# A change to a kernel

A Trainium2 kernel in Tile for eight cores. Each change is traced through the code before it is run; then its result is given, and at the end why.

## The inputs

From the reference program:

~~~python
kernel_name = 'mk_early_fusion_d1_tok_img1024_r4_c20d71'
~~~

The reference program's inputs, by name, type and shape, before any split over the cores:

~~~text
x: bfloat16 [64, 3, 112, 112]
txt: bfloat16 [64, 32, 256]
L0_tok_W1: bfloat16 [768, 256]
L0_tok_b1: bfloat16 [256]
L0_tok_W2: bfloat16 [256, 256]
L0_tok_b2: bfloat16 [256]
L0_attn_w_attn: bfloat16 [768, 256]
L0_attn_w_proj: bfloat16 [256, 256]
L0_ffn_ln1_w: bfloat16 [256]
L0_ffn_ln1_b: bfloat16 [256]
L0_ffn_ln2_w: bfloat16 [256]
L0_ffn_ln2_b: bfloat16 [256]
L0_ffn_attn_gate_w: bfloat16 [256, 8]
L0_ffn_q_w: bfloat16 [8, 256, 128]
L0_ffn_q_b: bfloat16 [8, 128]
L0_ffn_k_w: bfloat16 [256, 128]
L0_ffn_k_b: bfloat16 [128]
L0_ffn_v_w: bfloat16 [256, 128]
L0_ffn_v_b: bfloat16 [128]
L0_ffn_o_w: bfloat16 [8, 128, 256]
L0_ffn_o_b: bfloat16 [8, 256]
L0_ffn_rel_table: bfloat16 [129, 128]
L0_ffn_ff_gate_w: bfloat16 [256, 16]
L0_ffn_ff_w1: bfloat16 [16, 256, 128]
L0_ffn_ff_b1: bfloat16 [16, 128]
L0_ffn_ff_w2: bfloat16 [16, 128, 256]
L0_ffn_ff_b2: bfloat16 [16, 256]
~~~

## The kernel

This version passes the check below.

~~~python
import math
import concourse.bass as bass
import concourse.tile as tile
from concourse import mybir
from concourse.masks import make_identity
BF = mybir.dt.bfloat16
F32 = mybir.dt.float32
AF = mybir.ActivationFunctionType
ALU = mybir.AluOpType
AX = mybir.AxisListType
NI = 8
T = 81
NT = NI * T
D = 256
P = 108
NTILE = NT // P
EPS = 1e-5
SHIFT = 80.0
ACT_E = (0, 1, 2, 3, 6, 9, 12)
EORD = tuple(range(16))
LAG = 2
GRP = (((0, 3),), ((0, 2), (2, 1)))
def input_shard_spec():
    return {
        "x": (("core_a", "core_b", "hbm"), None, None, None),
        "txt": (("core_a", "core_b", "hbm"), None, None),
    }
def kernel(tc: tile.TileContext, ins: dict, outs: list) -> None:
    nc = tc.nc
    out = outs[0]
    W = {k: v for k, v in ins.items()}
    with (
        tc.tile_pool(name="const", bufs=1) as cp,
        tc.tile_pool(name="work", bufs=2) as wp,
        tc.tile_pool(name="ps2", bufs=2, space=bass.MemoryType.PSUM) as pp2,
        tc.tile_pool(name="ps1", bufs=4, space=bass.MemoryType.PSUM) as pp1,
    ):
        ecm = tc.tile_pool(name="early", bufs=1)
        ep = ecm.__enter__()
        def ps_pair(dt=F32):
            return pp2.tile([128, 2, 512], F32, name="pair")
        def ps_one(shape, dt=F32):
            return pp1.tile(shape, dt, name="one")
        xs = ep.tile([112, 3, 8, 112], BF, name="xs")
        xap = ins["x"][:, :, :, :].rearrange("b c (gq py) w -> b gq c (py w)", py=8)
        for c in range(3):
            nc.sync.dma_start(out=xs[:, c].rearrange("p a w -> p (a w)"), in_=xap[:, :, c, :])
        w1 = ep.tile([128, 6, D], BF, name="w1")
        nc.scalar.dma_start(out=w1[:], in_=W["L0_tok_W1"][:, :].rearrange("(kc p) d -> p kc d", p=128))
        warm = ep.tile([128, 512], BF, name="warm")
        nc.vector.memset(warm[:], 0.0)
        ident = cp.tile([128, 128], BF, name="ident")
        make_identity(nc, ident[:])
        wps = ps_one([128, 512])
        for k in range(12):
            nc.tensor.matmul(wps[:], warm[:, 0:128], warm[:], start=True, stop=True)
        nc.scalar.preload_act_table_set("silu_and_others")
        vrow = ep.tile([36, 128], BF, name="vrow")
        o = 0
        VOFF = {}
        for nm, n in (("L0_tok_b1", 2), ("L0_ffn_ln1_w", 2), ("L0_ffn_ln1_b", 2), ("L0_ffn_ln2_w", 2),
                      ("L0_ffn_ln2_b", 2), ("L0_ffn_q_b", 8), ("L0_ffn_k_b", 1), ("L0_ffn_v_b", 1), ("L0_ffn_ff_b1", 16)):
            VOFF[nm] = (o, n)
            o += n
        def load_vec(eng, nm):
            o, n = VOFF[nm]
            a = W[nm]
            eng.dma_start(out=vrow[o:o + n, :], in_=a[:, :] if len(a.shape) == 2 else a[:].rearrange("(n p) -> n p", p=128))
        load_vec(nc.scalar, "L0_tok_b1")
        w2 = ep.tile([128, 2, D], BF, name="w2")
        nc.scalar.dma_start(out=w2[:], in_=W["L0_tok_W2"][:, :].rearrange("(kc p) d -> p kc d", p=128))
        wa = ep.tile([128, 6, D], BF, name="wa")
        nc.sync.dma_start(out=wa[:], in_=W["L0_attn_w_attn"][:, :].rearrange("(oc p) c -> p oc c", p=128))
        txt = ep.tile([128, 2, D], BF, name="txt")
        nc.sync.dma_start(out=txt[:], in_=ins["txt"][:, :, :].rearrange("(a b) t d -> (b t) a d", a=2))
        b2 = ep.tile([1, D], BF, name="b2")
        nc.scalar.dma_start(out=b2[:], in_=W["L0_tok_b2"][:].rearrange("(o d) -> o d", o=1))
        wpn = ep.tile([128, 2, D], BF, name="wpn")
        nc.sync.dma_start(out=wpn[:], in_=W["L0_attn_w_proj"][:, :].rearrange("(oc p) c -> p oc c", p=128))
        for nm in VOFF:
            if nm != "L0_tok_b1":
                load_vec(nc.gpsimd, nm)
        kw = cp.tile([128, 2, 128], BF, name="kw")
        nc.sync.dma_start(out=kw[:], in_=W["L0_ffn_k_w"][:, :].rearrange("(c p) h -> p c h", p=128))
        vw = cp.tile([128, 2, 128], BF, name="vw")
        nc.sync.dma_start(out=vw[:], in_=W["L0_ffn_v_w"][:, :].rearrange("(c p) h -> p c h", p=128))
        rt = ep.tile([128, 2, 128], BF, name="rt")
        nc.sync.dma_start(out=rt[:, 0, :], in_=W["L0_ffn_rel_table"][0:128, :])
        nc.sync.dma_start(out=rt[0:1, 1, :], in_=W["L0_ffn_rel_table"][128:129, :])
        agw = cp.tile([128, 2, 8], BF, name="agw")
        nc.sync.dma_start(out=agw[:], in_=W["L0_ffn_attn_gate_w"][:, :].rearrange("(c p) h -> p c h", p=128))
        qw = cp.tile([128, 8, 2, 128], BF, name="qw")
        nc.sync.dma_start(out=qw[:].rearrange("p e c h -> p (e c) h"), in_=W["L0_ffn_q_w"][:, :, :].rearrange("e (c p) h -> p (e c) h", p=128))
        ow = cp.tile([128, 8, D], BF, name="ow")
        nc.sync.dma_start(out=ow[:], in_=W["L0_ffn_o_w"][:, :, :].rearrange("e h d -> h e d"))
        ob = cp.tile([8, D], BF, name="ob")
        nc.sync.dma_start(out=ob[:], in_=W["L0_ffn_o_b"][:, :])
        fgw = cp.tile([128, 2, 16], BF, name="fgw")
        nc.sync.dma_start(out=fgw[:], in_=W["L0_ffn_ff_gate_w"][:, :].rearrange("(c p) h -> p c h", p=128))
        fb2 = cp.tile([16, D], BF, name="fb2")
        nc.sync.dma_start(out=fb2[:], in_=W["L0_ffn_ff_b2"][:, :])
        fw1 = cp.tile([128, 16, 2, 128], BF, name="fw1")
        nc.sync.dma_start(out=fw1[:].rearrange("p e c h -> p (e c) h"), in_=W["L0_ffn_ff_w1"][:, :, :].rearrange("e (c p) h -> p (e c) h", p=128))
        fw2 = cp.tile([128, 16, D], BF, name="fw2")
        nc.sync.dma_start(out=fw2[:], in_=W["L0_ffn_ff_w2"][:, :, :].rearrange("e h d -> h e d"))
        eps_t = cp.tile([128, 1], F32, name="eps_t")
        nc.vector.memset(eps_t[:], EPS)
        shift_t = cp.tile([128, 1], F32, name="shift_t")
        nc.vector.memset(shift_t[:], -SHIFT)
        ones = cp.tile([128, 1], BF, name="ones")
        nc.vector.memset(ones[:], 1.0)
        pm = cp.tile([128, 2], F32, name="pm")
        nc.vector.reduce_sum(
            pm[:].rearrange("p (a o) -> p a o", o=1),
            ident[:].rearrange("p (b a r) -> p a b r", a=2, r=16), axis=AX.XY)
        Sel = ep.tile([128, 4 * T], BF, name="Sel")
        nc.vector.memset(Sel[:], 0.0)
        for i in range(4):
            nc.vector.tensor_copy(Sel[32 * i:32 * i + 32, i * T + 49:(i + 1) * T], ident[32 * i:32 * i + 32, 32 * i:32 * i + 32])
        imask = ep.tile([1, 4, T], BF, name="imask")
        nc.vector.memset(imask[:], 1.0)
        nc.vector.memset(imask[:, :, 49:], 0.0)
        nc.vector.tensor_scalar_mul(pm[:], pm[:], 0.25)
        E = cp.tile([T, 16, T], BF, name="E")
        dk = ep.tile([T, T], F32, name="dk")
        nc.gpsimd.iota(dk[:], pattern=[[-1, T]], base=0, channel_multiplier=1, allow_small_or_imprecise_dtypes=True)
        dkm = ep.tile([T, T], F32, name="dkm")
        nc.gpsimd.tensor_scalar_min(dkm[:], dk[:], 0.0)
        c01 = ep.tile([T, T], BF, name="c01")
        nc.gpsimd.memset(c01[:], 1.0)
        nc.gpsimd.affine_select(out=c01[:], in_=c01[:], pattern=[[1, T]], compare_op=ALU.is_ge, fill=0.0, base=0, channel_multiplier=-1)
        HORD = []
        for r in range(4):
            for m in range(2):
                for par in range(2):
                    HORD.append(8 * m + 2 * r + par)
        pT = ep.tile([128, 3, 2, 392], BF, name="pT")
        xr = ep.tile([112, 3, 7, 8, 16], BF, name="xr")
        for c in range(3):
            nc.vector.tensor_copy(xr[:, c], xs[:, c].rearrange("p py (gw px) -> p gw py px", gw=7))
            tp = ps_one([128, 7, 112], BF)
            for gw in range(7):
                nc.tensor.transpose(tp[:, gw, :], xr[:, c, gw, :, :].rearrange("p a b -> p (a b)"), ident[:112, :112])
            eng = nc.scalar.copy if c == 1 else nc.vector.tensor_copy
            eng(pT[:, c].rearrange("p f (gw q) -> p f gw q", gw=7), tp[:].rearrange("p gw (q f) -> p f gw q", f=2))
        vT = cp.tile([128, 36], F32, name="vT")
        tp = ps_one([128, 36], BF)
        nc.tensor.transpose(tp[:], vrow[:], ident[:36, :36])
        nc.vector.tensor_copy(vT[:], tp[:])
        def vec(nm, i=0):
            return vT[:, VOFF[nm][0] + i:VOFF[nm][0] + i + 1]
        sT = ep.tile([128, 2, NI, T], BF, name="sT")
        nc.gpsimd.memset(sT[:, :, :, 49:], 0.0)
        for dh in range(2):
            ps = ps_one([128, 392])
            for kc in range(6):
                nc.tensor.matmul(ps[:], w1[:, kc, dh * 128:(dh + 1) * 128], pT[:, kc // 2, kc % 2, :], start=(kc == 0), stop=(kc == 5))
            for b in range(0, NI, 4):
                last = nc.scalar.activation(
                    sT[:, dh, b:b + 4, 0:49].rearrange("p b (gh gw) -> p b gh gw", gw=7),
                    ps[:].rearrange("p (gw b gh) -> p b gh gw", gw=7, b=8)[:, b:b + 4],
                    AF.Silu, bias=vec("L0_tok_b1", dh),
                )
        with tc.issue_after(last.ins):
            tload = nc.scalar.preload_act_table_set("natural_log_exp_and_others")
        waT = cp.tile([128, 2, 768], BF, name="waT")
        for c in range(2):
            tp = ps_one([128, 768], BF)
            for oc in range(6):
                nc.tensor.transpose(tp[:, oc * 128:(oc + 1) * 128], wa[:, oc, c * 128:(c + 1) * 128], ident[:])
            nc.vector.tensor_copy(waT[:, c, :], tp[:])
        wpT = cp.tile([128, 2, D], BF, name="wpT")
        tp = ps_one([128, 2, D], BF)
        for c in range(2):
            for oc in range(2):
                nc.tensor.transpose(tp[:, c, oc * 128:(oc + 1) * 128], wpn[:, oc, c * 128:(c + 1) * 128], ident[:])
        nc.vector.tensor_copy(wpT[:], tp[:])
        SC = 128.0 ** -0.5
        R = cp.tile([128, 161 + 47], BF, name="R")
        rbe = cp.tile([128, 2], F32, name="rbe")
        tp = ps_one([128, 2, 128], BF)
        nc.tensor.transpose(tp[:, 0, :], rt[:, 0, :], ident[:])
        nc.tensor.transpose(tp[:, 1, 0:1], rt[0:1, 1, :], ident[0:1, 0:1])
        nc.vector.tensor_scalar_mul(rbe[:, 0:1], tp[:, 0, 0:1], SC)
        nc.vector.tensor_scalar_mul(rbe[:, 1:2], tp[:, 1, 0:1], SC)
        nc.vector.tensor_scalar_mul(R[:, 16:144], tp[:, 0, :], SC)
        nc.vector.tensor_copy(R[:, 0:16], rbe[:, 0:1].to_broadcast([128, 16]))
        nc.vector.tensor_copy(R[:, 144:208], rbe[:, 1:2].to_broadcast([128, 64]))
        vbd = ep.tile([128, 8, 8], BF, name="vbd")
        nc.vector.memset(vbd[:], 0.0)
        nc.vector.tensor_copy(vbd[:].rearrange("p a b -> p (a b)")[:, 0:64:9], vec("L0_ffn_v_b").to_broadcast([128, 8]))
        b1d = ep.tile([128, 16, 16], BF, name="b1d")
        nc.vector.memset(b1d[:], 0.0)
        o1 = VOFF["L0_ffn_ff_b1"][0]
        for e in range(16):
            if e not in ACT_E:
                nc.vector.tensor_copy(b1d[:, e, e:e + 1], vT[:, o1 + e:o1 + e + 1])
        nb1 = cp.tile([128, 16], F32, name="nb1")
        nc.vector.tensor_scalar_mul(nb1[:], vT[:, o1:o1 + 16], -1.0)
        Cm = cp.tile([8, D], BF, name="Cm")
        C2 = cp.tile([16, D], BF, name="C2")
        def build_consts():
            ps = ps_one([8, D])
            for e in range(8):
                nc.tensor.matmul(ps[:], vbd[:, e, :], ow[:, e, :], start=(e == 0), stop=(e == 7))
            nc.vector.tensor_tensor(Cm[:], ps[:], ob[:], ALU.add)
            ps = ps_one([16, D])
            for e in range(16):
                nc.tensor.matmul(ps[:], b1d[:, e, :], fw2[:, e, :], start=(e == 0), stop=(e == 15))
            nc.vector.tensor_tensor(C2[:], ps[:], fb2[:], ALU.add)
        sTf = sT[:].rearrange("p c b t -> p c (b t)")
        h = cp.tile([P, NTILE, D], F32, name="h")
        h1 = cp.tile([P, NTILE, D], F32, name="h1")
        xT = cp.tile([128, 2, NT], BF, name="xT")
        Qm = cp.tile([128, 2, 2, NT], BF, name="Qm")
        kT = cp.tile([128, 2, NT], BF, name="kT")
        Vx = cp.tile([T, NI, 16, 17], BF, name="Vx")
        nc.gpsimd.memset(Vx[:, :, :, 16:17], 1.0)
        yT = cp.tile([128, 2, NT], BF, name="yT")
        src = cp.tile([P, NTILE, D], F32, name="src")
        x1T = cp.tile([128, 2, NT], BF, name="x1T")
        qT = cp.tile([128, 8, NT], BF, name="qT")
        k2T = cp.tile([128, 2, 372], BF, name="k2T")
        nc.gpsimd.memset(k2T[:, :, 324:], 0.0)
        V2 = cp.tile([T, NI, 128], BF, name="V2")
        ctT = cp.tile([128, 8, NT], BF, name="ctT")
        gT = cp.tile([8, NT], BF, name="gT")
        x2 = cp.tile([P, NTILE, D], F32, name="x2")
        hx = cp.tile([P, NTILE, D], F32, name="hx")
        x2T = cp.tile([128, 2, NT], BF, name="x2T")
        g2T = cp.tile([16, NT], BF, name="g2T")
        fin = cp.tile([P, NTILE, D], BF, name="fin")
        def bcast(dst, row):
            src_ap = bass.AP(tensor=row.tensor, offset=row.offset, ap=[list(row.ap[0]), [0, 128], list(row.ap[1])])
            nc.sync.dma_start(out=dst, in_=src_ap)
        def stats(srct, ha, nm):
            mv = wp.tile([P, 3, 2], F32, name="mv" + nm)
            for jj in range(3):
                st = wp.tile([P, 6], F32, name="st" + nm)
                nc.vector.bn_stats(st[:], srct[:, ha * 3 + jj, :])
                nc.vector.bn_aggr(mv[:, jj, :], st[:])
            return mv
        def rsqrt(dst, var, nm):
            ln = wp.tile([P, 3], F32, name="ln" + nm)
            nc.scalar.activation(ln[:], var, AF.Ln, bias=eps_t[:P, :])
            nc.scalar.activation(dst, ln[:], AF.Exp, scale=-0.5)
        def to_T(srct, ha, mv, rs, dstT, w=None, b=None, nm=""):
            tp = ps_one([128, 2, 324], BF)
            for jj in range(3):
                xb = wp.tile([P, D], BF, name="xb")
                nc.vector.tensor_scalar(xb[:], srct[:, ha * 3 + jj, :], mv[:, jj, 0:1], rs[:, jj:jj + 1], ALU.subtract, ALU.mult)
                for c in range(2):
                    nc.tensor.transpose(tp[:, c, jj * P:(jj + 1) * P], xb[:, c * 128:(c + 1) * 128], ident[:P, :P])
            sl = slice(ha * 324, (ha + 1) * 324)
            if w is None:
                nc.vector.tensor_copy(dstT[:, :, sl], tp[:])
            else:
                nc.vector.tensor_scalar(dstT[:, 0, sl], tp[:, 0, :], vec(w, 0), vec(b, 0), ALU.mult, ALU.add)
                nc.scalar.activation(dstT[:, 1, sl], tp[:, 1, :], AF.Identity, bias=vec(b, 1), scale=vec(w, 1))
        def tok_out(ha):
            for jj in range(3):
                j = ha * 3 + jj
                ps = ps_one([P, D])
                tl = slice(jj * P, (jj + 1) * P)
                nc.tensor.matmul(ps[:], Sel[:, tl], txt[:, ha, :], start=True, stop=False)
                nc.tensor.matmul(ps[:], imask[:].rearrange("o i t -> o (i t)")[:, tl], b2[:], start=False, stop=False)
                for c in range(2):
                    nc.tensor.matmul(ps[:], sTf[:, c, j * P:(j + 1) * P], w2[:, c, :], start=False, stop=(c == 1))
                nc.scalar.copy(h[:, j, :], ps[:])
                yield
        def attn_qkv(ha):
            mv = stats(h, ha, "a")
            yield
            rs = wp.tile([P, 3], F32, name="rsa")
            rsqrt(rs[:], mv[:, :, 1], "a")
            to_T(h, ha, mv, rs, xT)
            yield
            sl = slice(ha * 324, (ha + 1) * 324)
            for m in range(2):
                ps = ps_one([128, 324])
                for c in range(2):
                    nc.tensor.matmul(ps[:], waT[:, c, m * 128:(m + 1) * 128], xT[:, c, sl], start=(c == 0), stop=(c == 1))
                nc.scalar.activation(Qm[:, m, 0, sl], ps[:], AF.Copy, scale=pm[:, 0:1])
                nc.vector.tensor_scalar_mul(Qm[:, m, 1, sl], ps[:], pm[:, 1:2])
                ps = ps_one([128, 324])
                for c in range(2):
                    nc.tensor.matmul(ps[:], waT[:, c, 256 + m * 128:256 + (m + 1) * 128], xT[:, c, sl], start=(c == 0), stop=(c == 1))
                nc.vector.tensor_copy(kT[:, m, sl], ps[:])
                yield
            for i2 in range(2):
                ps = ps_one([128, 2, D])
                i0 = ha * 4 + i2 * 2
                for ii in range(2):
                    for c in range(2):
                        nc.tensor.matmul(ps[:T, ii, :], xT[:, c, (i0 + ii) * T:(i0 + ii + 1) * T], waT[:, c, 512:768], start=(c == 0), stop=(c == 1))
                nc.scalar.copy(Vx[:, i0:i0 + 2, :, 0:16], ps[:T].rearrange("p i (hh d) -> p i hh d", d=16))
                yield
        def attn_core(ha):
            PTs = {}
            def scores(ii):
                s0 = (ha * 4 + ii) * T
                PT = PTs[ii] = wp.tile([T, 16 * T + 47], BF, name="PT", bufs=3)
                nc.gpsimd.memset(PT[:, 16 * T:], 0.0)
                for rp in range(2):
                    S = ps_pair()
                    for r2 in range(2):
                        r = rp * 2 + r2
                        for m in range(2):
                            nc.tensor.matmul(
                                S[:T, r2, m * 162:(m + 1) * 162],
                                kT[32 * r:32 * r + 32, m, s0:s0 + T],
                                Qm[32 * r:32 * r + 32, m, :, s0:s0 + T],
                                start=True, stop=True,
                            )
                    nc.scalar.activation(
                        PT[:, rp * 648:(rp + 1) * 648].rearrange("p (a b) -> p a b", a=2),
                        S[:T, :, 0:324], AF.Exp)
                Ef = E[:].rearrange("p a q -> p (a q)")
                nc.vector.tensor_tensor(PT[:, 0:972], PT[:, 0:972], Ef[:, 0:972], ALU.mult)
                nc.gpsimd.tensor_tensor(PT[:, 972:1296], PT[:, 972:1296], Ef[:, 972:1296], ALU.mult)
            tp = ps_one([128, 2, 4, 82], BF)
            def values(ii):
                i = ha * 4 + ii
                PT = PTs[ii]
                yps = ps_one([128, 16, 17])
                for idx, hd in enumerate(HORD):
                    nc.tensor.matmul(yps[:, hd, :], PT[:, idx * T:idx * T + 128], Vx[:, i, hd, :], start=True, stop=True)
                rc = rcA[:, i, :]
                nc.vector.reciprocal(rc, yps[:T, :, 16])
                yb = wp.tile([T, 16, 16], BF, name="yb")
                nc.vector.tensor_tensor(yb[:], yps[:T, :, 0:16], rc.rearrange("p (a o) -> p a o", o=1).to_broadcast([T, 16, 16]), ALU.mult)
                ybf = yb[:].rearrange("p a b -> p (a b)")
                for c in range(2):
                    nc.tensor.transpose(tp[:, c, ii, 0:T], ybf[:, c * 128:(c + 1) * 128], ident[:T, :T])
            scores(0)
            yield
            for ii in range(4):
                if ii < 3:
                    scores(ii + 1)
                    yield
                values(ii)
                yield
            sl = slice(ha * 324, (ha + 1) * 324)
            nc.scalar.copy(yT[:, :, sl].rearrange("p c (i t) -> p c i t", t=T), tp[:, :, :, 0:T])
            for jj in range(3):
                j = ha * 3 + jj
                ps = ps_one([P, D])
                for c in range(2):
                    nc.tensor.matmul(ps[:], yT[:, c, j * P:(j + 1) * P], wpT[:, c, :], start=(c == 0), stop=(c == 1))
                nc.vector.tensor_tensor(h1[:, j, :], ps[:], h[:, j, :], ALU.add)
            yield
        def topk_gates(lg, n, a, E_, G, nm):
            l = wp.tile([n, a, E_], F32, name="l" + nm)
            nc.vector.tensor_copy(l[:], lg)
            m8 = wp.tile([n, a, 8], F32, name="m8" + nm)
            for k in range(a):
                nc.vector.max(out=m8[:, k, :], in_=l[:, k, :])
            d = wp.tile([n, a, E_], F32, name="d" + nm)
            nc.vector.tensor_tensor(d[:], l[:], m8[:, :, 0:1].to_broadcast([n, a, E_]), ALU.subtract)
            nc.scalar.activation(d[:], d[:], AF.Exp)
            mk = wp.tile([n, a, E_], F32, name="mk" + nm)
            nc.vector.tensor_tensor(mk[:], l[:], m8[:, :, 1:2].to_broadcast([n, a, E_]), ALU.is_ge)
            nc.vector.tensor_tensor(mk[:], mk[:], d[:], ALU.mult)
            s = wp.tile([n, a], F32, name="s" + nm)
            nc.vector.reduce_sum(s[:], mk[:], axis=AX.X)
            nc.vector.reciprocal(s[:], s[:])
            nc.vector.tensor_tensor(G, mk[:], s[:].rearrange("p (a o) -> p a o", o=1).to_broadcast([n, a, E_]), ALU.mult)
        Gs = {}
        def moa_qkv(ha):
            mv = stats(h1, ha, "b")
            yield
            r1 = wp.tile([P, 3], F32, name="r1")
            rsqrt(r1[:], mv[:, :, 1], "b1")
            v2 = wp.tile([P, 3], F32, name="v2")
            nc.vector.tensor_tensor(v2[:], r1[:], r1[:], ALU.mult)
            nc.vector.tensor_tensor(v2[:], v2[:], mv[:, :, 1], ALU.mult)
            r2 = wp.tile([P, 3], F32, name="r2")
            rsqrt(r2[:], v2[:], "b2")
            nc.vector.tensor_tensor(r2[:], r2[:], r1[:], ALU.mult)
            to_T(h1, ha, mv, r2, x1T, "L0_ffn_ln1_w", "L0_ffn_ln1_b")
            for jj in range(3):
                j = ha * 3 + jj
                nc.gpsimd.tensor_scalar(src[:, j, :], h1[:, j, :], mv[:, jj, 0:1], r1[:, jj:jj + 1], ALU.subtract, ALU.mult)
            yield
            sl = slice(ha * 324, (ha + 1) * 324)
            ps = ps_one([128, 324])
            for c in range(2):
                nc.tensor.matmul(ps[:], kw[:, c, :], x1T[:, c, sl], start=(c == 0), stop=(c == 1))
            km = wp.tile([128, 4], F32, name="km")
            nc.vector.reduce_sum(km[:], ps[:].rearrange("p (i t) -> p i t", t=T), axis=AX.X)
            nc.vector.tensor_scalar_mul(km[:], km[:], -1.0 / T)
            for ii in range(4):
                nc.vector.tensor_scalar(k2T[:, ha, ii * T:(ii + 1) * T], ps[:, ii * T:(ii + 1) * T],
                                        km[:, ii:ii + 1], SC, ALU.add, ALU.mult)
            yield
            for e in range(8):
                ps = ps_one([128, 324])
                for c in range(2):
                    nc.tensor.matmul(ps[:], qw[:, e, c, :], x1T[:, c, sl], start=(c == 0), stop=(c == 1))
                if e % 4 != 1:
                    nc.scalar.activation(qT[:, e, sl], ps[:], AF.Identity, bias=vec("L0_ffn_q_b", e))
                else:
                    nc.vector.tensor_scalar_add(qT[:, e, sl], ps[:], vec("L0_ffn_q_b", e))
                if e % 2:
                    yield
            lg = ps_one([128, 4, 8])
            for ii in range(4):
                i = ha * 4 + ii
                for c in range(2):
                    nc.tensor.matmul(lg[:T, ii, :], x1T[:, c, i * T:(i + 1) * T], agw[:, c, :], start=(c == 0), stop=(c == 1))
            G = Gs[ha] = wp.tile([T, 4, 8], F32, name="G")
            topk_gates(lg[:T], T, 4, 8, G[:], "g1")
            ps = ps_one([128, 4, 128])
            for ii in range(4):
                i = ha * 4 + ii
                for c in range(2):
                    nc.tensor.matmul(ps[:T, ii, :], x1T[:, c, i * T:(i + 1) * T], vw[:, c, :], start=(c == 0), stop=(c == 1))
            nc.scalar.copy(V2[:, ha * 4:ha * 4 + 4, :], ps[:T])
            yield
        QB = [(0, 14), (14, 14), (28, 14), (42, 13), (55, 13), (68, 13)]
        def moa_core(ha):
            G = Gs[ha]
            PT2 = wp.tile([T, 32 * T + 47], BF, name="PT2")
            nc.gpsimd.memset(PT2[:, 32 * T:], 0.0)
            qv = qT[:].rearrange("p e (i t) -> p e i t", t=T)
            sl = slice(ha * 324, (ha + 1) * 324)
            for q0, nb in QB:
                S = ps_one([128, 512])
                Sv = S[:, 0:32 * nb].rearrange("p (i e q) -> p i e q", i=4, e=8)
                for ii in range(4):
                    i = ha * 4 + ii
                    nc.tensor.matmul(Sv[:, ii], k2T[:, ha, ii * T:ii * T + 128], qv[:, :, i, q0:q0 + nb],
                                     start=(ii == 0), stop=False, skip_group_check=True)
                for q in range(nb):
                    st = 80 - (q0 + q)
                    nc.tensor.matmul(Sv[:, :, :, q], R[:, st:st + 128],
                                     qv[:, :, ha * 4:ha * 4 + 4, q0 + q].rearrange("p e i -> p i e"),
                                     start=False, stop=(q == nb - 1), skip_group_check=True)
                nc.scalar.activation(
                    PT2[:, 0:32 * T].rearrange("p (g q) -> p g q", q=T)[:, :, q0:q0 + nb],
                    S[:T, 0:32 * nb].rearrange("p (g q) -> p g q", q=nb), AF.Exp, bias=shift_t[:T, :])
                yield
            sm = ps_one([128, 32])
            for j in range(32):
                nc.tensor.matmul(sm[:, j:j + 1], PT2[:, j * T:j * T + 128], ones[:T, :], start=True, stop=True)
            nc.vector.reciprocal(rcB[:, ha, :], sm[:T, :])
            fbf = wp.tile([T, 32], BF, name="fbf")
            nc.vector.tensor_tensor(fbf[:], rcB[:, ha, :], G[:].rearrange("p a e -> p (a e)"), ALU.mult)
            row = wp.tile([1, 16 * 324], BF, name="row", bufs=1)
            frow = row[:, 0:32 * T]
            nc.sync.dma_start(out=frow, in_=fbf[:])
            fbc = wp.tile([128, T, 4, 8], BF, name="fbc", bufs=1)
            bcast(fbc[:].rearrange("p t a e -> p (t a e)"), frow)
            Gb = wp.tile([T, 4, 8], BF, name="Gb")
            nc.vector.tensor_copy(Gb[:], G[:])
            gtp = ps_one([8, 4, 82], BF)
            for ii in range(4):
                nc.tensor.transpose(gtp[:, ii, 0:T], Gb[:, ii, :], ident[:T, :T])
            nc.vector.tensor_copy(gT[:, sl].rearrange("p (i t) -> p i t", t=T), gtp[:, :, 0:T])
            yield
            for ii in range(4):
                i = ha * 4 + ii
                for g in range(2):
                    cx = ps_one([128, 324])
                    nc.tensor.matmul(cx[:], V2[:, i, :], PT2[:, (ii * 8 + g * 4) * T:(ii * 8 + g * 4 + 4) * T], start=True, stop=True)
                    nc.vector.tensor_tensor(
                        ctT[:, g * 4:g * 4 + 4, i * T:(i + 1) * T],
                        cx[:].rearrange("p (e q) -> p e q", e=4),
                        fbc[:, :, ii, g * 4:g * 4 + 4].rearrange("p q e -> p e q"), ALU.mult)
                yield
            for jj in range(3):
                j = ha * 3 + jj
                ps = ps_one([P, D])
                tsl = slice(j * P, (j + 1) * P)
                nc.tensor.matmul(ps[:], gT[:, tsl], Cm[:], start=True, stop=False)
                for e in range(8):
                    nc.tensor.matmul(ps[:], ctT[:, e, tsl], ow[:, e, :], start=False, stop=(e == 7))
                nc.vector.tensor_tensor(x2[:, j, :], ps[:], src[:, j, :], ALU.add)
                nc.gpsimd.tensor_tensor(hx[:, j, :], x2[:, j, :], h1[:, j, :], ALU.add)
                yield
        def moe(ha):
            mv = stats(x2, ha, "c")
            rs = wp.tile([P, 3], F32, name="rsc")
            rsqrt(rs[:], mv[:, :, 1], "c")
            yield
            to_T(x2, ha, mv, rs, x2T, "L0_ffn_ln2_w", "L0_ffn_ln2_b")
            sl = slice(ha * 324, (ha + 1) * 324)
            lg = ps_one([P, 3, 16])
            for jj in range(3):
                j = ha * 3 + jj
                for c in range(2):
                    nc.tensor.matmul(lg[:, jj, :], x2T[:, c, j * P:(j + 1) * P], fgw[:, c, :], start=(c == 0), stop=(c == 1))
            G2 = wp.tile([P, 3, 16], BF, name="G2")
            topk_gates(lg[:], P, 3, 16, G2[:], "g2")
            gtp = ps_one([16, 324], BF)
            for jj in range(3):
                nc.tensor.transpose(gtp[:, jj * P:(jj + 1) * P], G2[:, jj, :], ident[:P, :P])
            nc.vector.tensor_copy(g2T[:, sl], gtp[:])
            grow = wp.tile([1, 16 * 324], BF, name="row", bufs=1)
            nc.sync.dma_start(out=grow[:], in_=g2T[:, sl])
            gbc = wp.tile([128, 16, 324], BF, name="gbc", bufs=1)
            for e in range(0, 16, 4):
                bcast(gbc[:, e:e + 4, :].rearrange("p e t -> p (e t)"), grow[:, e * 324:(e + 4) * 324])
            yield
            mh = ps_pair()
            for t0, nt in GRP[ha]:
                acc = ps_pair()
                def av(jj):
                    return acc[:P, jj // 2, (jj % 2) * D:(jj % 2 + 1) * D]
                h0, s0 = t0 * P, ha * 324 + t0 * P
                n = nt * P
                hTs = {}
                def up(e):
                    ps = mh[:, e % 2, 0:n]
                    for c in range(2):
                        nc.tensor.matmul(ps, fw1[:, e, c, :], x2T[:, c, s0:s0 + n], start=(c == 0), stop=(c == 1))
                    hT = hTs[e] = wp.tile([128, 324], BF, name="hT", bufs=4)
                    if e in ACT_E:
                        hr = wp.tile([128, 324], BF, name="hr", bufs=4)
                        nc.scalar.activation(hr[:, 0:n], ps, AF.Relu, bias=vec("L0_ffn_ff_b1", e))
                        nc.gpsimd.tensor_tensor(hT[:, 0:n], hr[:, 0:n], gbc[:, e, h0:h0 + n], ALU.mult)
                    else:
                        nc.vector.scalar_tensor_tensor(hT[:, 0:n], ps, nb1[:, e:e + 1], gbc[:, e, h0:h0 + n], ALU.max, ALU.mult)
                def down(e):
                    for jj in range(nt):
                        nc.tensor.matmul(av(jj), hTs[e][:, jj * P:(jj + 1) * P], fw2[:, e, :], start=False, stop=(e == 15),
                                         skip_group_check=True)
                for jj in range(nt):
                    nc.tensor.matmul(av(jj), g2T[:, s0 + jj * P:s0 + (jj + 1) * P], C2[:], start=(jj % 2 == 0), stop=False,
                                     skip_group_check=True)
                for k in range(16 + LAG):
                    if k < 16:
                        up(EORD[k])
                    if k >= LAG:
                        down(EORD[k - LAG])
                    yield
                for jj in range(nt):
                    j = ha * 3 + t0 + jj
                    nc.vector.tensor_tensor(fin[:, j, :], av(jj), hx[:, j, :], ALU.add)
                send(ha * 3 + t0, nt)
                yield
        def send(j0, nj):
            et = lp.tile([P, 8, nj, D], BF, name="every%d" % j0)
            with tc.collective(replica_groups=[list(range(8))], shared_outs=[et[:]], sems=1) as cc:
                (recv,) = cc.sems
                cc.remote_dma_broadcast_einops(
                    et[:].rearrange("p r a f -> p r (a f)"), fin[:, j0:j0 + nj, :].rearrange("p a f -> p (a f)"),
                    remote_sem=recv, repeat="R p f -> S p R f")
                cc.wait_inc(recv, 16, acquire=[et[:]])
            ov = out[:, :, :].rearrange("b t d -> (b t) d").rearrange("(r j p) d -> p r j d", r=8, p=P)
            for jj in range(nj):
                nc.sync.dma_start(out=ov[:, :, j0 + jj, :], in_=et[:, :, jj, :])
        def steps(fn, ha):
            g = fn(ha)
            done = False
            while not done:
                with nc.named_scope("%s%d" % (fn.__name__, ha)):
                    try:
                        next(g)
                    except StopIteration:
                        done = True
                if not done:
                    yield
        def run(*gens):
            gens = list(gens)
            while gens:
                for g in list(gens):
                    try:
                        next(g)
                    except StopIteration:
                        gens.remove(g)
        def seq(*pairs):
            for fn, ha in pairs:
                yield from steps(fn, ha)
        rcA = cp.tile([T, NI, 16], F32, name="rcA")
        rcB = cp.tile([T, 2, 32], F32, name="rcB")
        run(seq((tok_out, 0), (tok_out, 1)))
        with tc.issue_after(tload.ins):
            for idx, hd in enumerate(HORD):
                slope = 2.0 ** (-0.5 * (hd + 1))
                nc.scalar.activation(E[:, idx, :], dkm[:], AF.Exp, scale=slope)
            nc.gpsimd.tensor_tensor(E[:], E[:], c01[:].rearrange("k (o q) -> k o q", o=1).to_broadcast([T, 16, T]), ALU.mult)
        run(steps(attn_qkv, 0))
        run(seq((attn_core, 0)), seq((attn_qkv, 1)))
        build_consts()
        ecm.__exit__(None, None, None)
        lcm = tc.tile_pool(name="late", bufs=1, reuse_waits="tile")
        lp = lcm.__enter__()
        run(seq((moa_qkv, 0)), seq((attn_core, 1)))
        run(seq((moa_core, 0)), seq((moa_qkv, 1)))
        run(seq((moe, 0)), seq((moa_core, 1)))
        run(seq((moe, 1)))
        lcm.__exit__(None, None, None)
~~~

## The check

Each version is built for the chip and then run in the instruction-level simulator with its race detector on. The run must end, and the outputs must be finite and agree with the reference within bounds. A version can fail by a data race, a semaphore race, a deadlock, NaN or inf, wrong values, a read of memory that it has not written, or a refusal by the build. The simulator fills memory that was never written with NaN and refuses most reads of bytes that still belong to an earlier tile. Tile gives a tile its slot at its first write; tiles of one tag take their slots in the order in which the code first writes them, while other ready work may be reordered; a deadlock over slots is found when the kernel is built. The race detector takes semaphore waits and drains, with what follows from them, as order. Queue order serves between TensorE's matmuls and transposes, except in the row-tile case below; on another engine it does not order a compute instruction's write after an earlier compute instruction's read, whatever the distance. It also counts as data races, when nothing orders them, two engines on one PSUM bank and 32-partition quadrant, reads included; two matmuls from different row tiles of one tiling mode into one bank and quadrant; and two Pool instructions in which different Q7 cores both read or both write the same 16 partitions, the cores being counted from each operand's start partition. A wait on an engine's compute instruction covers its earlier compute instructions. Most reads of SBUF or PSUM bytes last written under another tensor's name are refused, padding included.

## Change 1, to the kernel above

~~~diff
--- before.py
+++ after.py
@@ -32,13 +32,16 @@
     with (
         tc.tile_pool(name="const", bufs=1) as cp,
         tc.tile_pool(name="work", bufs=2) as wp,
+        tc.tile_pool(name="psa", bufs=1, space=bass.MemoryType.PSUM) as ppa,
         tc.tile_pool(name="ps2", bufs=2, space=bass.MemoryType.PSUM) as pp2,
         tc.tile_pool(name="ps1", bufs=4, space=bass.MemoryType.PSUM) as pp1,
     ):
         ecm = tc.tile_pool(name="early", bufs=1)
         ep = ecm.__enter__()
-        def ps_pair(dt=F32):
-            return pp2.tile([128, 2, 512], F32, name="pair")
+        def ps_acc():
+            return ppa.tile([128, 768], F32, name="acc")
+        def ps_up():
+            return pp2.tile([128, 512], F32, name="up")
         def ps_one(shape, dt=F32):
             return pp1.tile(shape, dt, name="one")
         xs = ep.tile([112, 3, 8, 112], BF, name="xs")
@@ -301,20 +304,16 @@
                 s0 = (ha * 4 + ii) * T
                 PT = PTs[ii] = wp.tile([T, 16 * T + 47], BF, name="PT", bufs=3)
                 nc.gpsimd.memset(PT[:, 16 * T:], 0.0)
-                for rp in range(2):
-                    S = ps_pair()
-                    for r2 in range(2):
-                        r = rp * 2 + r2
-                        for m in range(2):
-                            nc.tensor.matmul(
-                                S[:T, r2, m * 162:(m + 1) * 162],
-                                kT[32 * r:32 * r + 32, m, s0:s0 + T],
-                                Qm[32 * r:32 * r + 32, m, :, s0:s0 + T],
-                                start=True, stop=True,
-                            )
-                    nc.scalar.activation(
-                        PT[:, rp * 648:(rp + 1) * 648].rearrange("p (a b) -> p a b", a=2),
-                        S[:T, :, 0:324], AF.Exp)
+                for r in range(4):
+                    S = ps_up() if r < 2 else ps_one([128, 512])
+                    for m in range(2):
+                        nc.tensor.matmul(
+                            S[:T, m * 162:(m + 1) * 162],
+                            kT[32 * r:32 * r + 32, m, s0:s0 + T],
+                            Qm[32 * r:32 * r + 32, m, :, s0:s0 + T],
+                            start=True, stop=True,
+                        )
+                    nc.scalar.activation(PT[:, r * 324:(r + 1) * 324], S[:T, 0:324], AF.Exp)
                 Ef = E[:].rearrange("p a q -> p (a q)")
                 nc.vector.tensor_tensor(PT[:, 0:972], PT[:, 0:972], Ef[:, 0:972], ALU.mult)
                 nc.gpsimd.tensor_tensor(PT[:, 972:1296], PT[:, 972:1296], Ef[:, 972:1296], ALU.mult)
@@ -350,16 +349,14 @@
                 nc.vector.tensor_tensor(h1[:, j, :], ps[:], h[:, j, :], ALU.add)
             yield
         def topk_gates(lg, n, a, E_, G, nm):
-            l = wp.tile([n, a, E_], F32, name="l" + nm)
-            nc.vector.tensor_copy(l[:], lg)
             m8 = wp.tile([n, a, 8], F32, name="m8" + nm)
             for k in range(a):
-                nc.vector.max(out=m8[:, k, :], in_=l[:, k, :])
+                nc.vector.max(out=m8[:, k, :], in_=lg[:, k, :])
             d = wp.tile([n, a, E_], F32, name="d" + nm)
-            nc.vector.tensor_tensor(d[:], l[:], m8[:, :, 0:1].to_broadcast([n, a, E_]), ALU.subtract)
+            nc.vector.tensor_tensor(d[:], lg, m8[:, :, 0:1].to_broadcast([n, a, E_]), ALU.subtract)
             nc.scalar.activation(d[:], d[:], AF.Exp)
             mk = wp.tile([n, a, E_], F32, name="mk" + nm)
-            nc.vector.tensor_tensor(mk[:], l[:], m8[:, :, 1:2].to_broadcast([n, a, E_]), ALU.is_ge)
+            nc.vector.tensor_tensor(mk[:], lg, m8[:, :, 1:2].to_broadcast([n, a, E_]), ALU.is_ge)
             nc.vector.tensor_tensor(mk[:], mk[:], d[:], ALU.mult)
             s = wp.tile([n, a], F32, name="s" + nm)
             nc.vector.reduce_sum(s[:], mk[:], axis=AX.X)
@@ -502,16 +499,15 @@
             for e in range(0, 16, 4):
                 bcast(gbc[:, e:e + 4, :].rearrange("p e t -> p (e t)"), grow[:, e * 324:(e + 4) * 324])
             yield
-            mh = ps_pair()
             for t0, nt in GRP[ha]:
-                acc = ps_pair()
+                acc = ps_acc()
                 def av(jj):
-                    return acc[:P, jj // 2, (jj % 2) * D:(jj % 2 + 1) * D]
+                    return acc[:P, jj * D:(jj + 1) * D]
                 h0, s0 = t0 * P, ha * 324 + t0 * P
                 n = nt * P
                 hTs = {}
                 def up(e):
-                    ps = mh[:, e % 2, 0:n]
+                    ps = ps_up()[:, 0:n]
                     for c in range(2):
                         nc.tensor.matmul(ps, fw1[:, e, c, :], x2T[:, c, s0:s0 + n], start=(c == 0), stop=(c == 1))
                     hT = hTs[e] = wp.tile([128, 324], BF, name="hT", bufs=4)
@@ -572,6 +568,10 @@
         def seq(*pairs):
             for fn, ha in pairs:
                 yield from steps(fn, ha)
+        def later(n, g):
+            for _ in range(n):
+                yield
+            yield from g
         rcA = cp.tile([T, NI, 16], F32, name="rcA")
         rcB = cp.tile([T, 2, 32], F32, name="rcB")
         run(seq((tok_out, 0), (tok_out, 1)))
@@ -580,14 +580,11 @@
                 slope = 2.0 ** (-0.5 * (hd + 1))
                 nc.scalar.activation(E[:, idx, :], dkm[:], AF.Exp, scale=slope)
             nc.gpsimd.tensor_tensor(E[:], E[:], c01[:].rearrange("k (o q) -> k o q", o=1).to_broadcast([T, 16, T]), ALU.mult)
-        run(steps(attn_qkv, 0))
-        run(seq((attn_core, 0)), seq((attn_qkv, 1)))
+        run(steps(attn_qkv, 0), later(3, steps(attn_qkv, 1)))
         build_consts()
         ecm.__exit__(None, None, None)
         lcm = tc.tile_pool(name="late", bufs=1, reuse_waits="tile")
         lp = lcm.__enter__()
-        run(seq((moa_qkv, 0)), seq((attn_core, 1)))
-        run(seq((moa_core, 0)), seq((moa_qkv, 1)))
-        run(seq((moe, 0)), seq((moa_core, 1)))
-        run(seq((moe, 1)))
+        half = ((attn_core, moa_qkv, moa_core, moe))
+        run(seq(*[(f, 0) for f in half]), later(6, seq(*[(f, 1) for f in half])))
         lcm.__exit__(None, None, None)
~~~

### Trace

1. Inventory, in diff order.
- Pools: a new `psa` (bufs=1, tag `acc`, [128,768] F32). `pair` becomes `up` ([128,512], bufs=2). `ps1` is unchanged.
- `scores`: four one-bank S tiles, two of tag `up` and two of tag `one`, with four Exp writes of 324 columns.
- `topk_gates`: the copy `l` is gone, so vector instructions read `lg` in PSUM.
- `moe`: `mh` is gone, `acc` comes from `ps_acc`, `av` indexes jj*256, and each `up(e)` takes a new `up` tile.
- `later(n, g)` is new. The two `attn_qkv` halves run 3 steps apart, and the whole chain attn_core, moa_qkv, moa_core, moe runs for both halves 6 steps apart.

2. PSUM space. An `acc` is 768*4 = 3072 bytes, padded to two banks. `up` takes 2 and `one` takes 4, so 2+2+4 = 8 banks, exactly what exists. `av(0)` and `av(1)` fill bytes 0..2047, and `av(2)` starts at 2048, the second bank. With `start=(jj % 2 == 0)`, jj=0 clears bank 0, jj=1 finds its bits clear and overwrites, and jj=2 clears bank 1. That is the zero-region rule for two groups sharing a bank in the Trainium skill's "PSUM — Partial Sum Buffer". No matmul output crosses a bank.

3. `scores`. Could two row tiles now meet in one bank? Row tile r reads `kT[32 * r:32 * r + 32, ...]`, and each r has its own S tile, hence its own bank while live. Both m matmuls of one S use the same row tile. A slot is reused only after its Exp has read it, which puts a wait between different row tiles. The columns match too: the old `rp * 648` plus 324 per r2 equals `r * 324`. Columns 0..323 are written and `S[:T, 0:324]` is read, so nothing unwritten is read.

4. `topk_gates`. `vector.max` reads `lg[:, k, :]` of 8 or 16 fp32. The two `tensor_tensor` calls take `lg` from PSUM and `m8` from SBUF, one PSUM input each, within the limit. All of `lg[:T]` or `lg[:]` is written by the matmuls before. Legal.

5. `attn_qkv` overlap. It yields six times: stats, to_T, two m, two i2. Half 1 starts three rounds later and writes columns 324.. of `xT`, `Qm`, `kT`, and `Vx` images 4..7, all disjoint from half 0. The `wp` tags have two slots and the `one` tiles are each used up within a step. No cycle shows here, and both halves finish before `ecm.__exit__`.

6. Step counts of the long run. `steps` yields only at inner yields, and a function's end runs on into the next. attn_core yields 1+3*2+1+1 = 9, moa_qkv 1+1+1+4+1 = 8, moa_core 6+1+4+3 = 14. So half 0 reaches moe step 1 in round 32, and half 1 in round 38.

7. Attention in that run. Half 0 writes PT in rounds 1, 2, 4, 6 and reads it in values at rounds 3, 5, 7, 8. Half 1's first PT comes in round 7, when the tiles of rounds 1 and 2 have been consumed. `tp` of half 0 is first written in round 3 and copied at the start of the step ending round 9. One held `one` slot plus transient tiles fits in four.

8. moa_core single slots. `fbc` of half 0 is written in its step 7 (round 24) and last read in its step 11 (round 28). Half 1 writes its own in round 30. `row` runs: moa_core(0) round 24, moa_core(1) round 30, moe(0) round 33, moe(1) round 39; each is finished by the broadcasts next to it. These close because every reader precedes the next writer in code.

9. moe, the same question for `gbc = wp.tile([128, 16, 324], BF, name="gbc", bufs=1)`. Half 0 writes it in round 33. Its readers are the `hT` writes of `up(e)`: e=0 in round 34, e=5 in round 39, e=6 in round 40, e=15 in round 49. Half 1 first writes its `gbc` in round 39. With a single slot, that broadcast cannot land until half 0's last reader, `up(15)` of round 49, has run.

10. Does that wait merely stall half 1? Look at `hT = hTs[e] = wp.tile([128, 324], BF, name="hT", bufs=4)`, one tag for both halves. Code order of first writes: half 0 e=6 (round 40), half 1 e=0 (round 40), half 0 e=7 (round 41), half 1 e=1, and so on. Half 1's e=0 is in `ACT_E`, so its `hT` is first written by `nc.gpsimd.tensor_tensor(hT[:, 0:n], hr[:, 0:n], gbc[:, e, h0:h0 + n], ALU.mult)`, which needs half 1's `gbc`.

11. The ring: half 1's `hT(0)` waits for half 1's `gbc`; that waits for release of half 0's `gbc`; the release waits for half 0's `up(7)`..`up(15)` to write `hT`; and half 0's `hT(7)` is first written after half 1's `hT(0)`, because tiles of one tag are first written in code order. Reordering other ready work cannot break it, since the order within a tag is fixed. Engine choice or DMA timing does not enter.

12. A second ring through `acc`, bufs=1. Half 0's `acc` is first written in round 34 and read by the `fin` adds after k=17, in round 52. Half 1's first `acc` write is in round 40. Half 1's `down` matmuls need it, so its `hT` tiles would be held; four of them would fill all four slots while half 0 still needs `hT` up to e=15. Even with `gbc` set aside, this closes a cycle.

13. Before the change, `run(seq((moe, 0)), seq((moa_core, 1)))` and then `run(seq((moe, 1)))` put all of moe(0) ahead of moe(1) in code, so neither ring existed. SBUF loses the two `l` tags and gains none, so space is no earlier obstacle.

14. Weighing. The PSUM layout, row tiles, operand rules and earlier stages close. The `gbc`/`hT` ring is certain on any schedule, and the `acc`/`hT` ring backs it up. A deadlock over slots is expected, found when the kernel is built, before any data could be compared.

Verdict before the run: it deadlocks (chance of passing: 3 in 100).

### Result

The version deadlocked.

~~~text
concourse.bass_interp.DeadlockException: Deadlock detected!
Tile acc_1885 (needed by I-1886, InstMatmult from kernel.py::525) is waiting for a slot of tag 'acc' (without tag= or offset=, a tile's tag is its name) of pool 'psa' (bufs=1); all of that tag's slots are held by acc_1702.
Tile up_1922 (needed by I-1923, InstMatmult from kernel.py::512) is waiting for a slot of tag 'up' (without tag= or offset=, a tile's tag is its name) of pool 'ps2' (bufs=2); all of that tag's slots are held by up_1896, up_1913.
Tile gbc_1868 (needed by I-1869, InstDMACopy from kernel.py::238) is waiting for a slot of tag 'gbc' (without tag= or offset=, a tile's tag is its name) of pool 'work' (bufs=1); all of that tag's slots are held by gbc_1689.
If the tiles on a line above must be live at the same time, raise bufs= for their tag or give some of them another tag.
Core 0, ins I-1887, InstMatmult from kernel.py::525 deadlocked waiting for instruction I-1886, InstMatmult from kernel.py::525 to start in instruction I-1887
Core 0, ins I-1894, InstTensorTensor from kernel.py::517 deadlocked waiting for instruction I-1869, InstDMACopy from kernel.py::238 to complete in instruction I-1894
Core 0, ins I-1900, InstTensorScalarPtr from kernel.py::519 deadlocked waiting for instruction I-1894, InstTensorTensor from kernel.py::517 to start in instruction I-1900
Core 0, ins I-1911, InstTensorTensor from kernel.py::517 deadlocked waiting for instruction I-1869, InstDMACopy from kernel.py::238 to complete in instruction I-1911
Core 0, ins I-1911, InstTensorTensor from kernel.py::517 deadlocked waiting for instruction I-1900, InstTensorScalarPtr from kernel.py::519 to start in instruction I-1911
Core 0, ins I-1917, InstTensorScalarPtr from kernel.py::519 deadlocked waiting for instruction I-1911, InstTensorTensor from kernel.py::517 to start in instruction I-1917
[cut]
~~~

## Trying a fix

Steps 9 and 12 found it: gbc_1868 waits for gbc_1689 and acc_1885 for acc_1702, each with bufs=1; up_1922 queues behind. A second two-bank acc exceeds eight banks. The repair puts every first write of moe(1) after moe(0)'s readers, keeping the earlier stages staggered by six.

~~~diff
--- before.py
+++ after.py
@@ -587,4 +587,5 @@
         lp = lcm.__enter__()
         half = ((attn_core, moa_qkv, moa_core, moe))
-        run(seq(*[(f, 0) for f in half]), later(6, seq(*[(f, 1) for f in half])))
+        run(seq(*[(f, 0) for f in half]), later(6, seq(*[(f, 1) for f in half[:3]])))
+        run(seq((moe, 1)))
         lcm.__exit__(None, None, None)
~~~

Half 1 now leaves the long run after moa_core, in round 37, and moe(1) follows moe(0) in code. For gbc, acc, hT and up, every release then precedes the first write that needs it. The fbc and row orders of step 8 stay, with row next taken by moe(0) in round 33. No space is added. What remains is a race or wrong value in the new PSUM layout, so far never executed; steps 2 to 4 speak against it. Chance of passing: 88 in 100.

The patched version passed the check.

The patched version passed in the simulator; it was not run on a chip. The waits for the `gbc` and `acc` slots can now be met, and attention, `moa_qkv` and `moa_core` pass while staggered by six rounds. The patch cures the fault. It gives up the overlap of the two `moe` halves, the last stage of the change's stagger; half 1's gating moves back too. In the messages the `gbc` ring closes without the `acc` line; that the `acc` ring would close alone is not shown.

## Why change 1 failed

The deciding rule comes from the check's text: a tile takes its slot at its first write, and one tag's tiles are first written in code order, whatever other work is reordered. A slot whose last reader needs a later tile of such a tag can therefore stay held. Before the change, `run(seq((moe, 1)))` came after all of `moe` 0, which protected the single `gbc` slot.

On a chip. The build stops while the instructions are being ordered, so no program exists and nothing reaches a chip.

The trace in hindsight. The trace's forecast was right. Steps 9 to 11 decided it, and the count of step 6 that they rest on holds: 9+8+14 = 31 rounds put `moe` 0 at round 32, and half 1 comes six later. The chain I-1894, I-1900, I-1911, I-1917 alternates between source lines 517 and 519, the Pool and Vector writes; in the code order of step 10 they are e=0 of half 1, e=7 of half 0, e=1 of half 1 and e=8 of half 0.

Step 12's `acc` ring is partly seen, in the line for the `acc` tag; no run shows that it would close without the `gbc` ring. The patched version has neither, since half 1's `moe` follows half 0's in code.

The failing build ran no instruction, so it tested neither the values nor the races that steps 2 to 8 bear on. The patched version keeps the PSUM layout, the row tile split, the direct reads of `lg` and the stagger before `moe`, and it passes in the simulator, which agrees with those steps.

To carry over. When two halves of a loop are interleaved in code, follow each tag they share: a tile of one half that holds the last slot of its tag closes a cycle if the other half's write to a second shared tag needs that slot, and the first half must still write tiles of the second tag, later in code, before it can release the slot.
